# A change to a kernel

A Trainium2 kernel in Tile for eight cores. Each change is traced through the code before it is run; then its result is given, and at the end why.

## The inputs

From the reference program:

~~~python
kernel_name = 'mk_sandwich_d1_jaxref_r8_dd99a0'
~~~

The reference program's inputs, by name, type and shape, before any split over the cores:

~~~text
L0_attn_hidden_states: bfloat16 [16, 512, 128]
L0_attn_Wq: bfloat16 [128, 1024]
L0_attn_Wk: bfloat16 [128, 256]
L0_attn_Wv: bfloat16 [128, 256]
L0_attn_Wo: bfloat16 [1024, 128]
L0_attn_Wg1: bfloat16 [128, 16]
L0_attn_Wg2: bfloat16 [16, 256]
L0_attn_bg2: bfloat16 [256]
L0_attn_g_norm_weight: bfloat16 [64]
L0_ffn_router_w: bfloat16 [8, 128]
L0_ffn_router_b: bfloat16 [8]
L0_ffn_gate_w: bfloat16 [8, 512, 128]
L0_ffn_up_w: bfloat16 [8, 512, 128]
L0_ffn_down_w: bfloat16 [8, 128, 512]
~~~

## The kernel

This version passes the check below. Parts that the changes do not touch are left out, as marked.

~~~python
from concourse import mybir, bass
import concourse.tile as tile
DT = mybir.dt
F32, BF, H16, FR = DT.float32, DT.bfloat16, DT.float16, DT.float32r
AF = mybir.ActivationFunctionType
OP = mybir.AluOpType
PSUM = bass.MemoryType.PSUM
ALL = [list(range(8))]
def input_shard_spec():
    c = ("core_a", "core_b", "hbm")
    return {
        "L0_attn_hidden_states": (c, None, None),
# ... lines 13 to 16 left out
def kernel(tc, ins, outs):
    nc = tc.nc
    from contextlib import ExitStack
    with ExitStack() as st:
        P = lambda name, bufs=1, **kw: st.enter_context(tc.tile_pool(name=name, bufs=bufs, **kw))
        const = P("const")
        per = P("persist")
        wk = P("work", 2)
        ps = P("ps", 1, space=PSUM)
        dram = P("dram", 1, space=bass.MemoryType.DRAM)
        body(tc, nc, ins, outs, const, per, wk, ps, dram)
def nosync(tc, frm, to):
    tc.add_manual_dep(
        frm.ins, to.ins.name,
        mybir.DependencyInfo(mybir.DependencyClass.NoSync, mybir.DependencyReason.DATA),
        reason="act table order",
    )
def after(tc, frm, to):
    tc.add_manual_dep(
        frm.ins, to.ins.name,
        mybir.DependencyInfo(mybir.DependencyClass.Sync, mybir.DependencyReason.DATA),
        reason="scattered rows",
    )
def body(tc, nc, ins, outs, const, per, wk, ps, dram):
    V, G, S, T = nc.vector, nc.gpsimd, nc.scalar, nc.tensor
    out = outs[0]
    hs = ins["L0_attn_hidden_states"]
    x = per.tile([128, 2, 2, 2, 128], BF, name="x")
    xv = hs.rearrange("b (u p i) h -> u b p i h", u=2, i=2)
    wg1 = const.tile([128, 16], BF, name="wg1")
    wg2 = const.tile([17, 256], BF, name="wg2")
    wq0 = wk.tile([128, 1024], BF, tag="rq", bufs=1, name="wq0")
    wkk = const.tile([128, 256], BF, name="wkk")
    wv = const.tile([128, 256], BF, name="wv")
    wraw = wk.tile([128, 3, 4, 128], BF, tag="w3", bufs=1, name="wraw")
    gw, uw, dw = wraw[:, 0], wraw[:, 1], wraw[:, 2]
    wo = const.tile([128, 2, 4, 128], BF, name="wo")
    rw = const.tile([8, 128], BF, name="rw")
    rb = const.tile([128, 8], BF, name="rb")
    gnw = const.tile([16, 64], BF, name="gnw")
    L = nc.sync.dma_start
    for b in range(2):
        L(out=x[:, 0, b], in_=xv[0, b])
    L(out=wg1[:], in_=ins["L0_attn_Wg1"][:, :])
    L(out=wg2[0:16, :], in_=ins["L0_attn_Wg2"][:, :])
    L(out=wg2[16:17, :], in_=ins["L0_attn_bg2"][None, :])
    L(out=wkk[:], in_=ins["L0_attn_Wk"][:, :])
    L(out=wq0[:], in_=ins["L0_attn_Wq"][:, :])
    L(out=wv[:], in_=ins["L0_attn_Wv"][:, :])
    for b in range(2):
        L(out=x[:, 1, b], in_=xv[1, b])
    L(out=gw, in_=ins["L0_ffn_gate_w"][0].rearrange("(k p) h -> p k h", p=128))
    L(out=uw, in_=ins["L0_ffn_up_w"][0].rearrange("(k p) h -> p k h", p=128))
    L(out=dw, in_=ins["L0_ffn_down_w"][0].rearrange("h (k f) -> h k f", k=4))
    wo_v = ins["L0_attn_Wo"].rearrange("(p c j d) n -> c d p j n", p=2, c=2, j=4, d=64)
    L(out=gnw[:], in_=ins["L0_attn_g_norm_weight"][:].partition_broadcast(16))
    for c in range(2):
        for p in range(2):
            L(out=wo[c * 64:(c + 1) * 64, p], in_=wo_v[c, :, p])
    L(out=rw[:], in_=ins["L0_ffn_router_w"][:, :])
    L(out=rb[:], in_=ins["L0_ffn_router_b"][:].partition_broadcast(128))
    eps_cache = {}
    def cst(v, n=1):
        if (v, n) not in eps_cache:
            t = const.tile([128, n], F32, name=f"cst{len(eps_cache)}")
            V.memset(t[:], v)
            eps_cache[(v, n)] = t
        return eps_cache[(v, n)]
    cst(-0.5, 4)
    identh = const.tile([128, 128], H16, name="identh")
    V.memset(identh[:], 0.0)
    G.affine_select(out=identh[:], in_=identh[:], compare_op=OP.not_equal, fill=1.0, base=0,
                    pattern=[[-1, 128]], channel_multiplier=1)
    tri = const.tile([128, 132], BF, name="tri")
    V.memset(tri[:], 0.0)
    for ch in range(2):
        o = ch * 64
        V.memset(tri[o:o + 32, o:o + 64], 1.0 / 16)
        G.affine_select(out=tri[o:o + 32, o:o + 64], in_=tri[o:o + 32, o:o + 64], compare_op=OP.is_gt,
                        fill=0.0, base=0, pattern=[[-1, 64]], channel_multiplier=1)
        V.memset(tri[o + 32:o + 64, o:o + 64], -1.0 / 16)
        G.affine_select(out=tri[o + 32:o + 64, o:o + 64], in_=tri[o + 32:o + 64, o:o + 64], compare_op=OP.is_ge,
                        fill=0.0, base=-32, pattern=[[1, 64]], channel_multiplier=-1)
        V.memset(tri[o:o + 32, 128 + 2 * ch:129 + 2 * ch], -1.0 / 16)
        V.memset(tri[o + 32:o + 64, 129 + 2 * ch:130 + 2 * ch], -1.0 / 16)
    mask = const.tile([128, 64], BF, name="mask")
    V.memset(mask[:], 1.0)
    for c in range(2):
        m = mask[c * 64:(c + 1) * 64, :]
        G.affine_select(out=m, in_=m, compare_op=OP.is_ge, fill=0.0, base=0, pattern=[[1, 64]],
                        channel_multiplier=-1)
    zT = per.tile([17, 2, 512], H16, name="zT")
# ... lines 109 to 124 stand in the diff
        for c in range(2):
            S.activation(wq[:, p, :, c], wq0v[:, p, :, c], AF.Copy)
    bank = lambda tag, bufs, dt=F32, n=512: ps.tile([128, n], dt, tag=tag, bufs=bufs, name=tag)
    mm = lambda dt=F32, n=512: bank("mm", 2, dt, n)
    mo = lambda: bank("mo", 3)
    order = []
    def act_chain(*insts):
        for i in insts:
            if order:
                nosync(tc, i, order[-1])
            order.append(i)
        return insts[-1]
    def table(name):
        return act_chain(S.preload_act_table_set(name))
    table("natural_log_exp_and_others")
    NT = 15
    zero_disp = []
    disp = dram.tile([NT * 128, 128], H16, name="disp")
    ydr = dram.tile([NT * 128, 128], F32, name="ydr")
    ztile = const.tile([128, 128], H16, name="ztile")
    def ln_stats(src_aps, tag, pool):
        st6 = wk.tile([128, 4, 6], F32, tag="st6", name="st6")
        mv = wk.tile([128, 4, 2], F32, tag="mv" + tag, name="mv")
        for i, a in enumerate(src_aps):
            V.bn_stats(st6[:, i], a)
            V.bn_aggr(mv[:, i], st6[:, i])
        rs = wk.tile([128, 4], F32, tag="rs" + tag, name="rs")
        if pool:
            ve = wk.tile([128, 4], F32, tag="ve", name="ve")
            V.tensor_scalar(ve[:], mv[:, :, 1], 1e-5, None, OP.add)
            G.tensor_tensor(rs[:], ve[:], cst(-0.5, 4)[:], OP.pow)
        else:
            lnv = wk.tile([128, 4], F32, tag="ve", name="lnv")
            act_chain(S.activation(lnv[:], mv[:, :, 1], AF.Ln, bias=cst(1e-5)[:]),
                      S.activation(rs[:], lnv[:], AF.Exp, scale=-0.5))
        nm = wk.tile([128, 4], F32, tag="nm" + tag, name="nm")
        V.scalar_tensor_tensor(nm[:], mv[:, :, 0], -1.0, rs[:], OP.mult, OP.mult)
        return rs, nm
    xT = per.tile([128, 2, 512], H16, name="xT")
    qs = per.tile([128, 8, 2, 512], FR, name="qs")
    Es = {}
    Fds = {}
    sp = per.tile([128, 2, 4, 256], BF, name="sp")
    ABt = per.tile([128, 2, 2, 2, 4, 2], F32, name="ABt")
    wdec = per.tile([128, 2, 2, 8], F32, name="wdec")
    def pre(u, dt=F32, n=512):
        return bank("mo", 3, dt, n) if u else bank("mm", 2, dt, n)
# ... lines 172 to 178 stand in the diff
            T.transpose(pt[:, i * 128:(i + 1) * 128], xn[:, i], identh[:])
        V.tensor_copy(xT[:, u].rearrange("h (b p i) -> h b i p", b=2, i=2),
                      pt[:, 0:512].rearrange("h (b i p) -> h b i p", b=2, i=2))
        pz = pre(u)
        T.matmul(pz[0:16, :], wg1[:], xT[:, u], start=True, stop=True)
        V.tensor_copy(zT[0:16, u], pz[0:16, :])
    def gates(u):
        table("softplus")
        for h in range(2):
            pg = pre(u)
            for i in range(2):
                tkn = (h * 2 + i) * 128
                T.matmul(pg[:, i * 256:(i + 1) * 256], zT[:, u, tkn:tkn + 128], wg2[:], start=True, stop=True)
            act_chain(S.activation(sp[:, u, h * 2:h * 2 + 2].rearrange("p a b -> p (a b)"), pg[:], AF.Softplus,
                                   scale=-1.0))
# ... lines 194 to 200 stand in the diff
            for i in range(4):
# ... lines 202 to 208 stand in the diff
        o = 1 - u
        if u:
            V.tensor_tensor(ws[:, :, :, 0], ABt[:, 0, :, :, 3, 1], ABt[:, 1, :, :, 0, 0], OP.add)
# ... lines 212 to 272 stand in the diff
            for c in range(2):
                cs = slice(c * 64, (c + 1) * 64)
                G.affine_select(out=A[cs], in_=A[cs], compare_op=OP.is_ge, fill=0.0, base=0, pattern=[[0, 8], [1, 64]],
                                channel_multiplier=-1)
        if n < 7:
            pS = bank("pS", 1)
            if n > 0:
                T.matmul(pS[:, 0:256], identr[:], Sst[b][:].rearrange("p a b -> p (a b)"), start=True, stop=False,
                         skip_group_check=True)
# ... lines 282 to 288 stand in the diff
            if n > 0:
                T.matmul(po[:, p * 256:(p + 1) * 256], Sst[b][:, p], qs[:, p * 4:(p + 1) * 4, u, t0:t0 + 64],
                         start=False, stop=True)
        if n < 7:
            s2 = wk.tile([128, 2, 128], FR, tag=f"S{b}", name="s2")
            V.tensor_tensor(s2[:], pS[:, 0:256].rearrange("p (a b) -> p a b", a=2),
# ... lines 295 to 404 stand in the diff
        rank = pr[:, 0:32].rearrange("q (i e) -> q i e", e=8)
        cnt = pr[:, 32:40]
        for i in range(4):
            T.matmul(cnt, ones[:], Ms[:, i], start=(i == 0), stop=(i == 3))
        T.matmul(pr[:, 0:32], below[:], Ms[:].rearrange("q i e -> q (i e)"), start=True, stop=False,
                 skip_group_check=True)
        for d in range(1, 4):
            T.matmul(pr[:, d * 8:32], ones[:], Ms[:, 0:4 - d].rearrange("q i e -> q (i e)"), start=False, stop=True,
                     skip_group_check=True)
        t8 = wk.tile([128, 8, 4], F32, bufs=1, name="t8")
        V.tensor_tensor(t8[:], cnt[:, :, None].to_broadcast([128, 8, 4]),
                        iota128[:, None, :].to_broadcast([128, 8, 4]), OP.is_gt)
        nt = wk.tile([128, 8], F32, bufs=1, name="nt")
        V.tensor_reduce(nt[:], t8[:], mybir.AxisListType.X, OP.add)
        tb8 = wk.tile([128, 8, 8], F32, bufs=1, name="tb8")
        V.tensor_tensor(tb8[:], lt8[:], nt[:, None, :].to_broadcast([128, 8, 8]), OP.mult)
        base = wk.tile([128, 8], F32, bufs=1, name="base")
        V.tensor_reduce(base[:], tb8[:], mybir.AxisListType.X, OP.add)
        pos = wk.tile([128, 4, 8], F32, bufs=1, name="pos")
        V.scalar_tensor_tensor(pos[:], base[:, None, :].to_broadcast([128, 4, 8]), 128.0, rank, OP.mult, OP.add)
        sl3 = wk.tile([128, 2, 4, 8], F32, bufs=1, name="sl3")
        V.tensor_tensor(sl3[:], M[:], pos[:, None].to_broadcast([128, 2, 4, 8]), OP.mult)
        slf = wk.tile([128, 2, 4], F32, bufs=1, name="slf")
        V.tensor_reduce(slf[:], sl3[:], mybir.AxisListType.X, OP.add)
        slot = wk.tile([128, 2, 4], DT.int32, bufs=1, name="slot")
        V.tensor_copy(slot[:], slf[:])
# ... lines 431 to 437 stand in the diff
                after(tc, d, zero_disp[0])
                scat.append(d)
        ce = wk.tile([1, 8], F32, bufs=1, name="ce")
        V.tensor_tensor(ce[:], base[0:1], nt[0:1], OP.add)
        le = wk.tile([1, NT, 8], F32, bufs=1, name="le")
        V.tensor_tensor(le[:], ce[:, None, :].to_broadcast([1, NT, 8]), iota15[0:1, :, None].to_broadcast([1, NT, 8]),
                        OP.is_le)
        eid = wk.tile([1, NT], F32, bufs=1, name="eid")
# ... lines 446 to 455 stand in the diff
        ld = nc.sync.dma_start(out=xd[:], in_=disp.rearrange("(s p) h -> p s h", p=128))
        for d in scat:
            after(tc, ld, d)
        xdT = wk.tile([128, NT, 128], H16, tag="Fd", bufs=1, name="xdT")
        for t0 in (0, 8):
            m = min(8, NT - t0)
            pt = bank("mo", 3, H16, 1024)
            for t in range(m):
                T.transpose(pt[:, t * 128:(t + 1) * 128], xd[:, t0 + t], identh[:])
            V.tensor_copy(xdT[:, t0:t0 + m].rearrange("q t p -> q (t p)"), pt[:, 0:m * 128])
        for t in range(NT):
            if t % 4 == 0:
                m = min(4, NT - t)
                py = bank("ym", 1)
                ys = wk.tile([128, 4, 128], F32, tag="ys", name="ys")
            o = nc.values_load(eoff[0:1, t:t + 1], engines=[mybir.EngineType.PE], min_val=0, max_val=7 * 1536,
                               skip_runtime_bounds_check_because="clamped to 7 * 1536 above")
            pg = mo()
            for k in range(4):
                T.matmul(pg[:, k * 128:(k + 1) * 128], wallf[:, bass.ds(o + k * 128, 128)], xdT[:, t], start=True,
                         stop=True)
            pu = mo() if t % 2 else bank("pS", 1)
            for k in range(4):
                T.matmul(pu[:, k * 128:(k + 1) * 128], wallf[:, bass.ds(o + (512 + k * 128), 128)], xdT[:, t], start=True,
                         stop=True)
            sg = wk.tile([128, 512], BF, tag="sg", name="sg")
            act_chain(S.activation(sg[:], pg[:], AF.Silu))
            h = wk.tile([128, 512], BF, tag="h", name="h")
            V.tensor_tensor(h[:], pu[:], sg[:], OP.mult)
            for k in range(4):
                T.matmul(py[:, t % 4 * 128:(t % 4 + 1) * 128], h[:, k * 128:(k + 1) * 128],
                         wallf[:, bass.ds(o + (1024 + k * 128), 128)], start=(k == 0), stop=(k == 3))
            if t % 4 == m - 1:
                S.activation(ys[:, 0:m].rearrange("q a h -> q (a h)"), py[:, 0:m * 128], AF.Copy)
# ... lines 490 to 496 stand in the diff
            S.activation(acc[:, i], yg[:, 0, i], AF.Copy, scale=g[:, 0, i:i + 1])
            V.scalar_tensor_tensor(acc[:, i], yg[:, 1, i], g[:, 1, i:i + 1], acc[:, i], OP.mult, OP.add)
        return acc
    mine = per.tile([128, 2, 512], BF, name="mine")
    wall = per.tile([128, 8, 1536], BF, name="wall")
    wallf = wall[:].rearrange("q e f -> q (e f)")
    def expert(u, e, py):
        late = e >= 2
        pb = bank("pS", 1) if late else mm()
        T.matmul(pb[:], sele[:, e], wT[:], start=True, stop=True)
        wb = wk.tile([128, 512], H16, tag="wb", name="wb")
        S.activation(wb[:], pb[:], AF.Copy)
        xw = wk.tile([128, 512], H16, name="xw")
        V.tensor_tensor(xw[:], xfTs[u][:], wb[:], OP.mult)
        for k in range(4):
            pg = mo() if late else mm()
            T.matmul(pg[:], wall[:, e, k * 128:(k + 1) * 128], xfTs[u][:], start=True, stop=True)
            pu = mm()
            T.matmul(pu[:], wall[:, e, (4 + k) * 128:(5 + k) * 128], xw[:], start=True, stop=True)
            sg = wk.tile([128, 512], BF, name="sg")
            act_chain(S.activation(sg[:], pg[:], AF.Silu))
            h = wk.tile([128, 512], BF, name="h")
            V.tensor_tensor(h[:], pu[:], sg[:], OP.mult)
            for i in range(4):
                T.matmul(py[:, i * 128:(i + 1) * 128], h[:, i * 128:(i + 1) * 128],
                         wall[:, e, (8 + k) * 128:(9 + k) * 128],
                         start=(e == 0 and k == 0 and i == 0), stop=(e == 7 and k == 3), skip_group_check=True)
    ov = out.rearrange("(r b) (u p i) h -> u p (r b) (i h)", b=2, u=2, i=2)
    def finish(u, py):
        ya = [py[:, i] if u == 0 else py[:, i * 128:(i + 1) * 128] for i in range(4)]
        rs, nm = ln_stats(ya, "d", True)
        y2 = wk.tile([128, 4, 128], F32, tag="rq", bufs=1, name="y2")
        for i in range(4):
            S.activation(y2[:, i], ya[i], AF.Identity, scale=rs[:, i:i + 1],
                         bias=nm[:, i:i + 1])
        V.tensor_tensor(mine[:, u].rearrange("p (i h) -> p i h", i=4), y2[:], x1[:, u], OP.add)
        every = wk.tile([128, 8, 512], BF, tag="every", bufs=1, name="every")
        with tc.collective(replica_groups=ALL, shared_outs=[every[:]], sems=1) as cc:
            inc = cc.remote_dma_broadcast_einops(every[:], mine[:, u],
                                                 remote_sem=cc.sems[0], repeat="R p f -> S p R f")
            cc.wait_inc(cc.sems[0], inc, acquire=[every[:]])
        nc.sync.dma_start(out=ov[u], in_=every[:].rearrange("p r (b f) -> p (r b) f", b=2))
    front(0)
    gates(0)
    ident = const.tile([128, 128], BF, name="ident")
    G.tensor_copy(ident[:], identh[:])
    identr = const.tile([128, 128], FR, name="identr")
# ... lines 544 to 554 stand in the diff
        m = bd16[c * 64:(c + 1) * 64]
        G.affine_select(out=m, in_=m, compare_op=OP.is_equal, fill=0.0, base=-c, pattern=[[-2, 8], [1, 16]],
                        channel_multiplier=0)
    selg = const.tile([16, 8, 2, 64], H16, name="selg")
    G.affine_select(out=selg[:], in_=gnw[:, None, None, :].to_broadcast([16, 8, 2, 64]), compare_op=OP.is_equal,
                    fill=0.0, base=0, pattern=[[-2, 8], [-1, 2], [0, 64]], channel_multiplier=1)
    sele = const.tile([8, 8, 128], BF, name="sele")
    G.memset(sele[:], 1.0)
    G.affine_select(out=sele[:], in_=sele[:], compare_op=OP.is_equal, fill=0.0, base=0,
# ... lines 564 to 572 stand in the diff
    G.affine_select(out=below[:], in_=ones[:], compare_op=OP.is_gt, fill=0.0, base=0, pattern=[[1, 128]],
                    channel_multiplier=-1)
    iota128 = const.tile([128, 4], F32, name="iota128")
    G.iota(iota128[:], pattern=[[128, 4]], base=0, channel_multiplier=0, allow_small_or_imprecise_dtypes=True)
    iota15 = const.tile([128, NT], F32, name="iota15")
    G.iota(iota15[:], pattern=[[1, NT]], base=0, channel_multiplier=0, allow_small_or_imprecise_dtypes=True)
    lt8 = const.tile([128, 8, 8], F32, name="lt8")
    G.memset(lt8[:], 1.0)
    G.affine_select(out=lt8[:], in_=lt8[:], compare_op=OP.is_gt, fill=0.0, base=0, pattern=[[1, 8], [-1, 8]],
# ... lines 582 to 587 stand in the diff
        for k in range(4):
            T.transpose(pt[:, k * 128:(k + 1) * 128], src[:, k], ident[:])
        V.tensor_copy(wmine[:, g * 4:(g + 1) * 4, :].rearrange("p a b -> p (a b)"), pt[:, 0:512])
    rwT = const.tile([128, 8], BF, name="rwT")
    pt = bank("mo", 3, BF, 1024)
    T.transpose(pt[:, 0:8], rw[:], ident[0:8, 0:8])
    V.tensor_copy(rwT[:], pt[:, 0:8])
    with tc.collective(replica_groups=ALL, shared_outs=[wall[:]], sems=1) as cc:
# ... lines 596 to 618 stand in the diff
        expert(1, e, py1)
    finish(1, py1)
~~~

## The check

Each version is built for the chip and then run in the instruction-level simulator with its race detector on. The run must end, and the outputs must be finite and agree with the reference within bounds. A version can fail by a data race, a semaphore race, a deadlock, NaN or inf, wrong values, a read of memory that it has not written, or a refusal by the build. The simulator fills memory that was never written with NaN and refuses most reads of bytes that still belong to an earlier tile. Tile gives a tile its slot at its first write; tiles of one tag take their slots in the order in which the code first writes them, while other ready work may be reordered; a deadlock over slots is found when the kernel is built. The race detector takes semaphore waits and drains, with what follows from them, as order. Queue order serves between TensorE's matmuls and transposes, except in the row-tile case below; on another engine it does not order a compute instruction's write after an earlier compute instruction's read, whatever the distance. It also counts as data races, when nothing orders them, two engines on one PSUM bank and 32-partition quadrant, reads included; two matmuls from different row tiles of one tiling mode into one bank and quadrant; and two Pool instructions in which different Q7 cores both read or both write the same 16 partitions, the cores being counted from each operand's start partition. A wait on an engine's compute instruction covers its earlier compute instructions. Most reads of SBUF or PSUM bytes last written under another tensor's name are refused, padding included.

## Change 1, to the kernel above

~~~diff
--- before.py
+++ after.py
@@ -109,16 +109,16 @@
     V.memset(zT[:], 1.0)
     zf = cst(0.0)
     vbd = per.tile([128, 16, 2, 128], H16, name="vbd")
-    kbd = per.tile([128, 16, 2, 128], FR, name="kbd")
-    kbv = kbd[:].rearrange("q (b n) p d -> q b n p d", b=2)
+    kbd = per.tile([128, 2, 2, 2, 4, 128], FR, name="kbd")
     vbv = vbd[:].rearrange("q (b n) p d -> q b n p d", b=2)
     def zero_fill(u):
         for c in range(2):
             cs = slice((1 - c) * 64, (2 - c) * 64)
             for b in range(2):
-                for dst in (kbv, vbv):
-                    G.tensor_copy(dst[cs, b, u * 4:(u + 1) * 4, :, c * 64:(c + 1) * 64].rearrange("q a p d -> q (a p) d"),
-                                  zf[cs, :, None].to_broadcast([64, 8, 64]))
+                dc = slice(c * 64, (c + 1) * 64)
+                for dst in (kbd[cs, b, u, :, :, dc].rearrange("q p n d -> q (p n) d"),
+                            vbv[cs, b, u * 4:(u + 1) * 4, :, dc].rearrange("q n p d -> q (n p) d")):
+                    G.tensor_copy(dst, zf[cs, :, None].to_broadcast([64, 8, 64]))
     wq = const.tile([128, 2, 4, 2, 64], BF, name="wq")
     wq0v = wq0[:].rearrange("h (p c j d) -> h p j c d", p=2, c=2, j=4)
     for p in range(2):
@@ -172,7 +172,7 @@
     def front(u):
         xs = [x[:, u, i // 2, i % 2] for i in range(4)]
         rs, nm = ln_stats(xs, "a", False)
-        xn = wk.tile([128, 4, 128], H16, tag="xf", name="xn")
+        xn = wk.tile([128, 4, 128], H16, tag="xf", bufs=1, name="xn")
         pt = pre(u, H16, 1024)
         for i in range(4):
             V.tensor_scalar(xn[:, i], xs[i], rs[:, i:i + 1], nm[:, i:i + 1], OP.mult, OP.add)
@@ -194,7 +194,7 @@
         table("natural_log_exp_and_others")
     def decay(u):
         Es[u] = wk.tile([128, 2, 512], F32, tag="E", bufs=2, name="E")
-        Fds[u] = wk.tile([128, 2, 512], F32, tag="Fd", bufs=1, name="Fd")
+        Fds[u] = wk.tile([128, 2, 2, 256], F32, tag="Fd", bufs=1, name="Fd")
         pab = bank("ym", 1) if u else bank("pS", 1)
         for p in range(2):
             pb = pre(u)
@@ -202,7 +202,7 @@
                 l = sp[:, u, i, p * 128:(p + 1) * 128]
                 T.matmul(pb[:, i * 128:(i + 1) * 128], l, tri[:, 0:128], start=True, stop=True)
                 T.matmul(pab[:, p * 16 + i * 4:p * 16 + i * 4 + 4], l, tri[:, 128:132], start=True, stop=True)
-            act_chain(S.activation(Fds[u][:, p], pb[:], AF.Exp, scale=-1.0),
+            act_chain(S.activation(Fds[u][:, :, p], pb[:].rearrange("q (b t) -> q b t", b=2), AF.Exp, scale=-1.0),
                       S.activation(Es[u][:, p], pb[:], AF.Exp))
         V.tensor_copy(ABt[:, u].rearrange("q p b n t -> q (p b n t)"), pab[:, 0:32])
         ws = wk.tile([128, 2, 2, 4], F32, name="ws")
@@ -212,61 +212,67 @@
         V.tensor_tensor(ws[:, :, :, 1:4], ABt[:, u, :, :, 0:3, 1], ABt[:, u, :, :, 1:4, 0], OP.add)
         act_chain(S.activation(wdec[:, :, :, u * 4 - u:u * 4 + 3], ws[:, :, :, o:4], AF.Exp))
     kt = per.tile([128, 2, 7, 2, 128], BF, name="kt")
-    def proj(u):
+    def proj(u, b):
+        bs = slice(b * 256, (b + 1) * 256)
+        pk = pre(u)
         for p in range(2):
-            pk = pre(u)
-            T.matmul(pk[:], wkk[:, p * 128:(p + 1) * 128], xT[:, u], start=True, stop=True)
-            for c in range(2):
-                cs = slice(c * 64, (c + 1) * 64)
-                for b in range(2):
-                    V.scalar_tensor_tensor(
-                        kbv[cs, b, u * 4:(u + 1) * 4, p, c * 64:(c + 1) * 64],
-                        pk[cs, b * 256:(b + 1) * 256].rearrange("q (n s) -> q n s", s=64), 0.0,
-                        Fds[u][cs, p, b * 256:(b + 1) * 256].rearrange("q (n s) -> q n s", s=64), OP.max, OP.mult)
-        for b in range(2):
-            pv = pre(u)
-            for i in range(2):
-                t0 = b * 256 + i * 128
-                T.matmul(pv[:, i * 256:(i + 1) * 256], xT[:, u, t0:t0 + 128], wv[:], start=True, stop=True)
-            for r in range(2):
-                for c in range(2):
-                    S.activation(vbv[c * 64:(c + 1) * 64, b, u * 4 + r:u * 4 + 4:2, :, c * 64:(c + 1) * 64],
-                                 pv[r * 64:(r + 1) * 64, :].rearrange("q (n p c v) -> q n p c v", n=2, p=2, c=2)[:, :, :, c],
-                                 AF.Copy, scale=0.125)
-        for b in range(2):
-            for i in range(2):
-                n0 = u * 4 + i * 2
-                m = min(2, 7 - n0)
-                pt = pre(u, FR, 512)
-                for n in range(m):
-                    for p in range(2):
-                        T.transpose(pt[:, n * 256 + p * 128:n * 256 + (p + 1) * 128], kbd[:, b * 8 + n0 + n, p], identr[:])
-                S.activation(kt[:, b, n0:n0 + m].rearrange("q n p d -> q (n p d)"), pt[:, 0:m * 256].bitcast(F32), AF.Copy)
+            T.matmul(pk[:, p * 256:(p + 1) * 256], wkk[:, p * 128:(p + 1) * 128], xT[:, u, bs], start=True, stop=True)
+        for c in range(2):
+            cs = slice(c * 64, (c + 1) * 64)
+            V.scalar_tensor_tensor(
+                kbd[cs, b, u, :, :, c * 64:(c + 1) * 64].rearrange("q p n d -> q (p n) d"),
+                pk[cs, :].rearrange("q (a s) -> q a s", s=64), 0.0,
+                Fds[u][cs, b].rearrange("q p (n s) -> q (p n) s", s=64), OP.max, OP.mult)
         for p in range(2):
-            for j in range(4):
+            for jj in range(2):
                 pq = pre(u)
-                T.matmul(pq[:], wq[:, p, j].rearrange("h c d -> h (c d)"), xT[:, u], start=True, stop=True)
-                if j == 3 or (u and j == 1):
+                for j in range(2):
+                    T.matmul(pq[:, j * 256:(j + 1) * 256], wq[:, p, jj * 2 + j].rearrange("h c d -> h (c d)"),
+                             xT[:, u, bs], start=True, stop=True)
+                dst = qs[:, p * 4 + jj * 2:p * 4 + jj * 2 + 2, u, bs]
+                ev = Es[u][:, p, bs][:, None, :].to_broadcast([128, 2, 256])
+                if jj == 1 and (u or p):
                     rq = wk.tile([128, 512], F32, tag="rq", bufs=1, name="rq")
                     S.activation(rq[:], pq[:], AF.Relu)
-                    G.tensor_tensor(qs[:, p * 4 + j, u], rq[:], Es[u][:, p], OP.mult)
+                    G.tensor_tensor(dst, rq[:].rearrange("q (j t) -> q j t", j=2), ev, OP.mult)
                 else:
-                    V.scalar_tensor_tensor(qs[:, p * 4 + j, u], pq[:], 0.0, Es[u][:, p], OP.max, OP.mult)
+                    V.scalar_tensor_tensor(dst, pq[:].rearrange("q (j t) -> q j t", j=2), 0.0, ev, OP.max, OP.mult)
+        pv = pre(u)
+        for i in range(2):
+            t0 = b * 256 + i * 128
+            T.matmul(pv[:, i * 256:(i + 1) * 256], xT[:, u, t0:t0 + 128], wv[:], start=True, stop=True)
+        for r in range(2):
+            for c in range(2):
+                S.activation(vbv[c * 64:(c + 1) * 64, b, u * 4 + r:u * 4 + 4:2, :, c * 64:(c + 1) * 64],
+                             pv[r * 64:(r + 1) * 64, :].rearrange("q (n p c v) -> q n p c v", n=2, p=2, c=2)[:, :, :, c],
+                             AF.Copy, scale=0.125)
+        for i in range(2):
+            n0 = u * 4 + i * 2
+            m = min(2, 7 - n0)
+            pt = pre(u, FR, 512)
+            for n in range(m):
+                for p in range(2):
+                    T.transpose(pt[:, n * 256 + p * 128:n * 256 + (p + 1) * 128], kbd[:, b, u, p, n0 % 4 + n], identr[:])
+            S.activation(kt[:, b, n0:n0 + m].rearrange("q n p d -> q (n p d)"), pt[:, 0:m * 256].bitcast(F32), AF.Copy)
+    kt = per.tile([128, 2, 7, 2, 128], BF, name="kt")
     O = per.tile([128, 8, 2, 512], H16, name="O")
-    sq = per.tile([128, 8, 512], BF, name="sq")
-    rT = per.tile([16, 2, 512], H16, name="rT")
+    sqs = {}
     Sst = [None, None]
     def gla_chunk(b, n):
         ch = b * 8 + n
         u = n // 4
-        t0 = b * 256 + (n % 4) * 64
+        t1 = (n % 4) * 64
+        t0 = b * 256 + t1
+        if n % 4 == 0:
+            sqs[u, b] = wk.tile([128, 8, 256], BF, tag="sq", name="sq")
+        sq = sqs[u, b][:, :, t1:t1 + 64]
         pa = mm()
         for p in range(2):
-            T.matmul(pa[:, p * 256:(p + 1) * 256], kbd[:, ch, p], qs[:, p * 4:(p + 1) * 4, u, t0:t0 + 64],
+            T.matmul(pa[:, p * 256:(p + 1) * 256], kbd[:, b, u, p, n % 4], qs[:, p * 4:(p + 1) * 4, u, t0:t0 + 64],
                      start=True, stop=True)
         A = wk.tile([128, 8, 64], H16, name="A")
         pav = pa[:].rearrange("p (a t) -> p a t", t=64)
-        if b == 0:
+        if n % 2 == 0:
             V.tensor_tensor(A[:], pav, mask[:, None, :].to_broadcast([128, 8, 64]), OP.mult)
         else:
             S.activation(A[:], pav, AF.Copy)
@@ -282,7 +288,7 @@
             for p in range(2):
                 T.matmul(pS[:, p * 128:(p + 1) * 128], kt[:, b, n, p], vbd[:, ch, p], start=(n == 0), stop=True,
                          skip_group_check=True)
-        po = bank("pO", 1) if u or b else bank("ym", 1)
+        po = bank("pO", 1)
         for p in range(2):
             T.matmul(po[:, p * 256:(p + 1) * 256], vbd[:, ch, p], A[:, p * 4:(p + 1) * 4, :],
                      start=True, stop=(n == 0))
@@ -295,110 +301,121 @@
                             wdec[:, :, b, n][:, :, None].to_broadcast([128, 2, 128]), OP.mult)
             Sst[b] = s2
         S.activation(O[:, :, u, t0:t0 + 64], po[:].rearrange("p (a t) -> p a t", t=64), AF.Copy)
-        if b == 0 or n % 4 == 3:
-            V.tensor_tensor(sq[:, :, t0:t0 + 64], O[:, :, u, t0:t0 + 64], O[:, :, u, t0:t0 + 64], OP.mult)
-        else:
-            G.tensor_tensor(sq[:, :, t0:t0 + 64], O[:, :, u, t0:t0 + 64], O[:, :, u, t0:t0 + 64], OP.mult)
+        (V if n % 2 else G).tensor_tensor(sq, O[:, :, u, t0:t0 + 64], O[:, :, u, t0:t0 + 64], OP.mult)
     x1 = per.tile([128, 2, 4, 128], F32, name="x1")
-    silu_table = []
-    r1s = []
+    def ch(u, b, dt=F32, n=512):
+        return bank("mm", 2, dt, n) if u and b else bank("mo", 3, dt, n)
+    Ons = {}
+    def rms(u, b):
+        bs = slice(b * 256, (b + 1) * 256)
+        sq = sqs[u, b]
+        pr = ch(u, b)
+        for a in range(8):
+            T.matmul(pr[0:16, 0:256], bd16[:, a], sq[:, a], start=(a == 0), stop=(a == 7))
+        lnr = wk.tile([16, 256], F32, tag="lnr", bufs=1, name="lnr")
+        rT = wk.tile([16, 256], H16, tag="rT", name="rT")
+        exps(S.activation(lnr[:], pr[0:16, 0:256], AF.Ln, bias=cst(1e-6)[0:16]))
+        exps(S.activation(rT[:], lnr[:], AF.Exp, scale=-0.5))
+        On = Ons[u, b] = wk.tile([128, 8, 256], H16, tag="On", name="On")
+        for g in range(4):
+            pb = ch(u, b)
+            for a in range(2):
+                T.matmul(pb[:, a * 256:(a + 1) * 256], selg[:, g * 2 + a].rearrange("p a b -> p (a b)"), rT[:],
+                         start=True, stop=True)
+            pbv = pb
+            if g % 2:
+                pbv = wk.tile([128, 512], H16, tag="wb", name="rbc")
+                S.activation(pbv[:], pb[:], AF.Copy)
+            V.tensor_tensor(On[:, g * 2:g * 2 + 2], pbv[:].rearrange("q (a t) -> q a t", a=2),
+                            O[:, g * 2:g * 2 + 2, u, bs], OP.mult)
     set6 = []
-    On = per.tile([128, 8, 512], H16, name="On")
-    def ch(u, dt=F32, n=512):
-        return bank("mm", 2, dt, n) if u else bank("mo", 3, dt, n)
-    def rms(u, h, nh):
-        w = 256 // nh
-        cols = lambda t: t.rearrange("q (b t) -> q b t", b=2)[:, :, h * w:(h + 1) * w]
-        colsa = lambda t: t.rearrange("q a (b t) -> q a b t", b=2)[:, :, :, h * w:(h + 1) * w]
-        pr = ch(u)
-        pr2 = pr[0:16, 0:2 * w].rearrange("q (b t) -> q b t", b=2)
-        for a in range(8):
-            T.matmul(pr2, bd16[:, a], cols(sq[:, a]), start=(a == 0), stop=(a == 7))
-        lnr = wk.tile([16, 2, w], F32, tag="y1", bufs=1, name="lnr")
-        r1 = S.activation(lnr[:], pr2, AF.Ln, bias=cst(1e-6)[0:16])
-        r2 = S.activation(cols(rT[:, u]), lnr[:], AF.Exp, scale=-0.5)
-        if u == 0:
-            act_chain(r1, r2)
-        else:
-            nosync(tc, r1, set6[-1])
-            r1s.append(r2)
-        for g in range(8 // nh):
-            pb = ch(u)
-            pbv = pb[:].rearrange("q (a b t) -> q a b t", a=nh, b=2)
-            for a in range(nh):
-                T.matmul(pbv[:, a], selg[:, g * nh + a].rearrange("p a b -> p (a b)"), cols(rT[:, u]), start=True,
-                         stop=True)
-            if g % 2:
-                rbc = wk.tile([128, 512], H16, tag="wb", name="rbc")
-                S.activation(rbc[:], pb[:], AF.Copy)
-                pbv = rbc[:].rearrange("q (a b t) -> q a b t", a=nh, b=2)
-            V.tensor_tensor(colsa(On[:, g * nh:(g + 1) * nh]), pbv, colsa(O[:, g * nh:(g + 1) * nh, u]), OP.mult)
-    def attn_out(u):
-        py = bank("pO", 1) if u else bank("ym", 1)
-        for i in range(4):
-            c0 = (i // 2) * 256 + i % 2
+    def exps(inst):
+        nosync(tc, inst, set6[0])
+        set6.append(inst)
+        return inst
+    def ln2(src, tag):
+        st6 = wk.tile([128, 2, 6], F32, tag="st6" + tag, name="st6")
+        mv = wk.tile([128, 2, 2], F32, tag="mv" + tag, name="mv")
+        for i, a in enumerate(src):
+            V.bn_stats(st6[:, i], a)
+            V.bn_aggr(mv[:, i], st6[:, i])
+        lnv = wk.tile([128, 2], F32, tag="lv" + tag, name="lnv")
+        rs = wk.tile([128, 2], F32, tag="rs" + tag, name="rs")
+        exps(S.activation(lnv[:], mv[:, :, 1], AF.Ln, bias=cst(1e-5)[:]))
+        exps(S.activation(rs[:], lnv[:], AF.Exp, scale=-0.5))
+        nm = wk.tile([128, 2], F32, tag="nm" + tag, name="nm")
+        V.scalar_tensor_tensor(nm[:], mv[:, :, 0], -1.0, rs[:], OP.mult, OP.mult)
+        return rs, nm
+    def attn_out(u, b):
+        On = Ons[u, b]
+        py = bank("pO", 1) if u and b else bank("ym", 1)
+        for i in range(2):
             for a in range(8):
-                T.matmul(py[:, i * 128:(i + 1) * 128], On[:, a, c0:c0 + 255:2], wo[:, a // 4, a % 4],
+                T.matmul(py[:, i * 128:(i + 1) * 128], On[:, a, i:i + 255:2], wo[:, a // 4, a % 4],
                          start=(a == 0), stop=(a == 7))
-        rs, nm = ln_stats([py[:, i * 128:(i + 1) * 128] for i in range(4)], "b", u == 1)
-        y1 = wk.tile([128, 4, 128], F32, tag="y1", bufs=1, name="y1")
-        for i in range(4):
-            V.tensor_scalar(y1[:, i], x[:, u, i // 2, i % 2], nm[:, i:i + 1], None, OP.add)
-        for i in range(4):
-            V.scalar_tensor_tensor(x1[:, u, i], py[:, i * 128:(i + 1) * 128], rs[:, i:i + 1], y1[:, i], OP.mult, OP.add)
+        rs, nm = ln2([py[:, i * 128:(i + 1) * 128] for i in range(2)], "e")
+        y1 = wk.tile([128, 2, 128], F32, tag="y1b", bufs=1, name="y1")
+        for i in range(2):
+            V.tensor_scalar(y1[:, i], x[:, u, b, i], nm[:, i:i + 1], None, OP.add)
+        for i in range(2):
+            V.scalar_tensor_tensor(x1[:, u, b * 2 + i], py[:, i * 128:(i + 1) * 128], rs[:, i:i + 1], y1[:, i], OP.mult,
+                                   OP.add)
     xfTs = {}
     wT = per.tile([8, 512], BF, name="wT")
-    def router(u):
-        rs, nm = ln_stats([x1[:, u, i] for i in range(4)], "c", u == 1)
-        xf = wk.tile([128, 4, 128], H16, tag="xf", name="xf")
-        pt = ch(u, H16, 1024)
-        for i in range(4):
-            V.tensor_scalar(xf[:, i], x1[:, u, i], rs[:, i:i + 1], nm[:, i:i + 1], OP.mult, OP.add)
+    M = per.tile([128, 2, 4, 8], BF, name="M")
+    gx = per.tile([128, 2, 4], F32, name="gx")
+    xfs = []
+    def router(u, b):
+        rs, nm = ln2([x1[:, u, b * 2 + i] for i in range(2)], "c")
+        xf = wk.tile([128, 2, 128], H16, tag=f"xfu{u}", name="xf")
+        pt = ch(u, b, H16, 1024)
+        for i in range(2):
+            V.tensor_scalar(xf[:, i], x1[:, u, b * 2 + i], rs[:, i:i + 1], nm[:, i:i + 1], OP.mult, OP.add)
             T.transpose(pt[:, i * 128:(i + 1) * 128], xf[:, i], identh[:])
-        xfT = xfTs[u] = wk.tile([128, 512], H16, tag="xfT", bufs=1, name="xfT")
-        V.tensor_copy(xfT[:], pt[:, 0:512])
-        pl = ch(u)
-        for i in range(4):
+        if b == 0:
+            xfTs[u] = wk.tile([128, 512], H16, tag="xfT", bufs=1, name="xfT")
+        xfT = xfTs[u][:, b * 256:(b + 1) * 256]
+        V.tensor_copy(xfT, pt[:, 0:256])
+        pl = ch(u, b)
+        for i in range(2):
             T.matmul(pl[:, i * 8:(i + 1) * 8], xfT[:, i * 128:(i + 1) * 128], rwT[:], start=True, stop=True)
-        lg = wk.tile([128, 4, 8], F32, name="lg")
-        V.tensor_tensor(lg[:], pl[:, 0:32].rearrange("p (a b) -> p a b", b=8),
-                        rb[:, None, :].to_broadcast([128, 4, 8]), OP.add)
-        m8 = wk.tile([128, 4, 8], F32, name="m8")
-        i8 = wk.tile([128, 4, 8], DT.uint32, name="i8")
-        for i in range(4):
+        lg = wk.tile([128, 2, 8], F32, name="lg")
+        V.tensor_tensor(lg[:], pl[:, 0:16].rearrange("p (a b) -> p a b", b=8),
+                        rb[:, None, :].to_broadcast([128, 2, 8]), OP.add)
+        m8 = wk.tile([128, 2, 8], F32, name="m8")
+        i8 = wk.tile([128, 2, 8], DT.uint32, name="i8")
+        for i in range(2):
             V.max(m8[:, i], lg[:, i])
             V.max_index(i8[:, i], m8[:, i], lg[:, i])
-        if8 = wk.tile([128, 4, 2], F32, name="if8")
+        if8 = wk.tile([128, 2, 2], F32, name="if8")
         V.tensor_copy(if8[:], i8[:, :, 0:2])
-        df = wk.tile([128, 4], F32, name="df")
+        df = wk.tile([128, 2], F32, name="df")
+        V.tensor_tensor(df[:], m8[:, :, 1], m8[:, :, 0], OP.subtract)
+        ex = wk.tile([128, 2], F32, name="ex")
+        exps(S.activation(ex[:], df[:], AF.Exp))
+        g = gx[:, :, b * 2:b * 2 + 2] if u == 0 else wk.tile([128, 2, 2], F32, name="g")[:]
+        den = wk.tile([128, 2], F32, name="den")
+        V.tensor_scalar(den[:], ex[:], 1.0, None, OP.add)
+        V.reciprocal(g[:, 0], den[:])
+        V.tensor_tensor(g[:, 1], ex[:], g[:, 0], OP.mult)
         if u == 0:
-            V.tensor_tensor(df[:], m8[:, :, 1], m8[:, :, 0], OP.subtract)
-            return dispatch(xf, df, if8)
-        V.tensor_tensor(df[:], m8[:, :, 0], m8[:, :, 1], OP.subtract)
-        th = wk.tile([128, 4], F32, name="th")
-        tb = silu_table[-1]
-        nosync(tc, S.activation(th[:], df[:], AF.Tanh, scale=0.5), tb)
-        g = wk.tile([128, 4, 2], F32, name="g")
-        V.tensor_scalar(g[:, :, 0], th[:], 0.5, 0.5, OP.mult, OP.add)
-        V.tensor_scalar(g[:, :, 1], th[:], -0.5, 0.5, OP.mult, OP.add)
-        w2 = wk.tile([128, 2, 4, 8], F32, name="w2")
+            xfs.append(xf)
+            for k in range(2):
+                V.tensor_tensor(M[:, k, b * 2:b * 2 + 2], iota8[:, None, :].to_broadcast([128, 2, 8]),
+                                if8[:, :, k][:, :, None].to_broadcast([128, 2, 8]), OP.is_equal)
+            return
+        w2 = wk.tile([128, 2, 2, 8], F32, name="w2")
         for k in range(2):
-            V.tensor_tensor(w2[:, k], iota8[:, None, :].to_broadcast([128, 4, 8]),
-                            if8[:, :, k][:, :, None].to_broadcast([128, 4, 8]), OP.is_equal)
-            V.tensor_tensor(w2[:, k], w2[:, k], g[:, :, k][:, :, None].to_broadcast([128, 4, 8]), OP.mult)
-        w = wk.tile([128, 4, 8], BF, name="w")
+            V.tensor_tensor(w2[:, k], iota8[:, None, :].to_broadcast([128, 2, 8]),
+                            if8[:, :, k][:, :, None].to_broadcast([128, 2, 8]), OP.is_equal)
+            V.tensor_tensor(w2[:, k], w2[:, k], g[:, k][:, :, None].to_broadcast([128, 2, 8]), OP.mult)
+        w = wk.tile([128, 2, 8], BF, name="w")
         V.tensor_tensor(w[:], w2[:, 0], w2[:, 1], OP.add)
-        pw = ch(u, BF, 1024)
-        for i in range(4):
+        pw = ch(u, b, BF, 1024)
+        for i in range(2):
             T.transpose(pw[0:8, i * 128:(i + 1) * 128], w[:, i], ident[:])
-        V.tensor_copy(wT[:], pw[0:8, 0:512])
-    def dispatch(xf, df, if8):
-        ex = wk.tile([128, 4], F32, name="ex")
-        act_chain(S.activation(ex[:], df[:], AF.Exp))
-        M = wk.tile([128, 2, 4, 8], BF, bufs=1, name="M")
-        for k in range(2):
-            V.tensor_tensor(M[:, k], iota8[:, None, :].to_broadcast([128, 4, 8]),
-                            if8[:, :, k][:, :, None].to_broadcast([128, 4, 8]), OP.is_equal)
+        V.tensor_copy(wT[:, b * 256:(b + 1) * 256], pw[0:8, 0:256])
+    def dispatch():
         Ms = wk.tile([128, 4, 8], BF, bufs=1, name="Ms")
         V.tensor_tensor(Ms[:], M[:, 0], M[:, 1], OP.add)
         pr = mo()
@@ -431,7 +448,7 @@
         scat = []
         for i in range(4):
             for k in range(2):
-                d = G.indirect_dma_start(disp[:], bass.IndirectOffsetOnAxis(ap=slot[:, k, i:i + 1], axis=0), xf[:, i],
+                d = G.indirect_dma_start(disp[:], bass.IndirectOffsetOnAxis(ap=slot[:, k, i:i + 1], axis=0), xfs[i // 2][:, i % 2],
                                          None)
                 for e in scat:
                     tc.declare_no_dep(d.ins, e.ins, reason="every slot is written by one token")
@@ -446,10 +463,7 @@
         V.tensor_reduce(eid[:], le[:], mybir.AxisListType.X, OP.add)
         eoff = wk.tile([1, NT], DT.int32, bufs=1, name="eoff")
         V.tensor_scalar(eoff[:], eid[:], 7.0, 1536.0, OP.min, OP.mult)
-        g = wk.tile([128, 2, 4], F32, bufs=1, name="g0")
-        V.tensor_scalar(g[:, 1], ex[:], 1.0, None, OP.add)
-        V.reciprocal(g[:, 0], g[:, 1])
-        V.tensor_tensor(g[:, 1], ex[:], g[:, 0], OP.mult)
+        g = gx
         return slot, eoff, g, scat
     def sparse_moe(slot, eoff, g, scat):
         xd = wk.tile([128, NT, 128], H16, tag="w3", bufs=1, name="xd")
@@ -490,7 +504,7 @@
                 nc.sync.dma_start(out=ydr[(t - m + 1) * 128:(t + 1) * 128, :].rearrange("(s p) h -> p s h", p=128),
                                   in_=ys[:, 0:m])
         yg = wk.tile([128, 2, 4, 128], F32, tag="E", bufs=2, name="yg")
-        acc = wk.tile([128, 4, 128], F32, tag="y1", bufs=1, name="acc")
+        acc = wk.tile([128, 4, 128], F32, tag="ys", name="acc")
         for i in range(4):
             for k in range(2):
                 G.indirect_dma_start(yg[:, k, i], None, ydr[:], bass.IndirectOffsetOnAxis(ap=slot[:, k, i:i + 1], axis=0))
@@ -544,11 +558,17 @@
     G.tensor_copy(identr[:], identh[:])
     decay(0)
     zero_fill(0)
-    proj(0)
+    proj(0, 0)
     front(1)
+    for n in range(4):
+        gla_chunk(0, n)
+    proj(0, 1)
     gates(1)
     decay(1)
+    set6.append(order[-1])
     zero_fill(1)
+    for n in range(4):
+        gla_chunk(1, n)
     bd16 = const.tile([128, 8, 16], BF, name="bd16")
     G.memset(bd16[:], 1.0 / 64)
     for c in range(2):
@@ -564,9 +584,6 @@
                     pattern=[[-1, 8], [0, 128]], channel_multiplier=1)
     iota8 = const.tile([128, 8], F32, name="iota8")
     G.iota(iota8[:], pattern=[[1, 8]], base=0, channel_multiplier=0, allow_small_or_imprecise_dtypes=True)
-    for n in range(2):
-        for b in range(2):
-            gla_chunk(b, n)
     ones = const.tile([128, 128], BF, name="ones")
     G.memset(ones[:], 1.0)
     below = const.tile([128, 128], BF, name="below")
@@ -582,6 +599,8 @@
                     channel_multiplier=0)
     G.memset(ztile[:], 0.0)
     zero_disp.append(nc.sync.dma_start(out=disp.rearrange("(s p) h -> p s h", p=128), in_=ztile[:, None, :].to_broadcast([128, NT, 128])))
+    rms(0, 0)
+    proj(1, 0)
     wmine = per.tile([128, 12, 128], BF, name="wmine")
     for g, src in enumerate((gw, uw, dw)):
         pt = bank("mo", 3, BF, 1024)
@@ -596,23 +615,26 @@
         inc = cc.remote_dma_broadcast_einops(wall[:], wmine[:].rearrange("p a b -> p (a b)"),
                                              remote_sem=cc.sems[0], repeat="R p f -> S p R f")
         cc.wait_inc(cc.sems[0], inc, acquire=[wall[:]])
-    proj(1)
-    for n in range(2, 4):
-        for b in range(2):
-            gla_chunk(b, n)
-    set6.append(order[-1])
-    rms(0, 0, 2)
-    rms(0, 1, 2)
     for n in range(4, 8):
-        for b in range(2):
-            gla_chunk(b, n)
-    attn_out(0)
-    rms(1, 0, 1)
-    plan = router(0)
-    act_chain(r1s[-1])
-    silu_table.append(table("silu_and_others"))
-    attn_out(1)
-    router(1)
+        gla_chunk(0, n)
+    rms(0, 1)
+    proj(1, 1)
+    attn_out(0, 0)
+    for n in range(4, 8):
+        gla_chunk(1, n)
+    attn_out(0, 1)
+    router(0, 0)
+    router(0, 1)
+    plan = dispatch()
+    rms(1, 0)
+    attn_out(1, 0)
+    rms(1, 1)
+    router(1, 0)
+    attn_out(1, 1)
+    router(1, 1)
+    tb = table("silu_and_others")
+    for i in set6[1:]:
+        nosync(tc, tb, i)
     finish(0, sparse_moe(*plan))
     py1 = bank("pO", 1)
     for e in range(8):
~~~

### Trace

1. Hunks in order.
- 109: `kbd` becomes `[128, 2, 2, 2, 4, 128]`, indexed b, u, p, n, d. `zero_fill` uses new slices.
- 172: `xn` gets one buffer of tag "xf".
- 194 and 202: `Fds[u]` becomes `[128, b, p, 256]`, and its Exp writes through a (b t) view.
- 212: `proj(u, b)` handles one batch; `kt` is allocated a second time; `sq` becomes a work tile per (u, b); the choice of engine goes by `n % 2`.
- 282 and 295: `po` is always bank "pO"; `sq` is squared on V or G.
- From 295: `rms`, `attn_out` and `router` run per (u, b); `exps` replaces the chain; `ln2` is new; `M` and `gx` are persistent; `dispatch` takes no arguments.
- 431, 446, 490: the scatter reads `xfs`; `g = gx`; `acc` uses tag "ys".
- 544 to the end: the call order changes. `gla_chunk(0, 0..3)` now comes before `proj(0, 1)`, `gates(1)` and `decay(1)`.

2. `kbd` layout. For fixed b, u, `kbd[cs, b, u, :, :, dc]` has p step 512 and n step 128, so (p n) merges to 8 steps of 128. `pk` is filled at `p * 256` with 256 tokens, so its 64-wide block a is p*4+n. `Fds[u][cs, b]` has p step 256 and n step 64, which gives the same order. All three operands are [64, 8, 64] and start at partition 0 or 64. One tensor input is in PSUM, within the one that VectorE may take. Data fills rows c with columns c; `zero_fill` writes rows 1-c with columns c; together they cover each 128x128 block before the transposes read it.

3. `Fds` write. `pb` holds i = 0..3 at `i * 128`, with b = i // 2, so its (b t) view has b step 256. Destination `Fds[u][:, :, p]` is [128, 2, 256], equal in shape. Last trip of the transposes: u=1, n0=6, m=min(2, 1)=1, index `n0 % 4 + n` = 2, within 4.

4. The second `kt`. Is the first tile holding a slot for ever? `proj` and `gla_chunk` resolve `kt` when called, after the second assignment. The first is never written, and a slot is given at first write, so it takes none.

5. `qs`. `pq` has heads jj*2 and jj*2+1 at columns 0 and 256. `dst` is [128, 2, 256] and `ev` repeats E over the two heads. With `jj == 1 and (u or p)` the product runs on G from `rq` in SBUF, so GpSimd does not touch PSUM. Both forms cover all eight heads for `bs`.

6. The moved calls. New order: `decay(0)`, `zero_fill(0)`, `proj(0, 0)`, `front(1)`, `gla_chunk(0, 0)` to `gla_chunk(0, 3)`, `proj(0, 1)`, `gates(1)`, `decay(1)`. What does a chunk read? kbd, qs, vbd and kt for b=0, u=0 are all written by `zero_fill(0)` and `proj(0, 0)`. There is also the decay: `if n < 7:` leads to `V.tensor_tensor(s2[:], pS..., wdec[:, :, b, n]..., OP.mult)`.

7. Who writes `wdec[:, :, 0, n]`? Only `S.activation(wdec[:, :, :, u * 4 - u:u * 4 + 3], ws[:, :, :, o:4], AF.Exp)` is seen, with `o = 1 - u`.
- u=0: slice 0:3, from `ws[..., 1:4]`. Columns 0, 1, 2 are written in `decay(0)`.
- u=1: slice 3:7, from `ws[..., 0:4]`. Columns 3 to 6 are written in `decay(1)`.
Column 3 needs `ABt[:, 1, :, :, 0, 0]`, the first chunk of half 1, so `decay(0)` cannot form it.

8. Chunks against columns:
- `gla_chunk(0, 0)`: n=0, column 0, written.
- `gla_chunk(0, 2)`: n=2, column 2, written.
- `gla_chunk(0, 3)`: n=3, 3 < 7, so `s2` is formed with `wdec[:, :, 0, 3]`, and `decay(1)` has not been called.
Can reordering rescue it? Dependencies follow the traced order: the read at n=3 is recorded first, and the later Exp into 3:7 is a write after that read, so it waits for the read. No edge makes the read wait for the Exp. The tile already has its slot from `decay(0)`, so the slot does not hold back the read.

9. Could those bytes have been written some other way? `wdec` is `per.tile([128, 2, 2, 8], F32, name="wdec")` with no memset in the printed lines. Lines 115 to 124 and 172 to 208 are shown by the diff or print nothing on `wdec`, and the stretches still left out belong to other functions or constants. In the former order every chunk came after `decay(1)`, so column 3 was filled in time. Now the multiply takes never-written bytes, filled with NaN, on all 128 partitions and both p. `s2` becomes `Sst[0]`, which `gla_chunk(0, 4)` feeds to matmuls for state and output, so the value is used.

10. Remaining places. Tag "sq" has two buffers: (0,0) is read by `rms(0, 0)` before `gla_chunk(0, 4)` writes (1,0), and (0,1) by `rms(0, 1)` before `gla_chunk(1, 4)`. Tag "On": `attn_out(0, 0)` and `(0, 1)` precede `rms(1, 0)`. Tag "Fd", one buffer: half 0 is last read in `proj(0, 1)`, before `decay(1)`. The two `xfu0` tiles fill two buffers until the scatter. No slot cycle appears.

11. ACT tables. `set6[0]` is the Exp that ends `decay(1)`, after `gates(1)` has put back the log and exp set. Each `exps` instruction follows it, and `tb` follows them all, so Ln and Exp run under the right set. The Trainium skill's page on ScalarE says a function missing from the active set gives wrong results without a fault, which a load put before every activation that needs one normally prevents; these edges save table switches here.

12. PSUM. `attn_out(1, 1)` takes "pO" after the last chunk, and `py1` follows. `attn_out(0, b)` and `(1, 0)` take "ym" before `sparse_moe` does. The tags sum to 2+3+1+1+1 = 8 banks. Space: `sq` and `On` keep 8192 bytes each in total, `xf` grows by 1024, `rT` shrinks by 1024, and the y1 tag's 2048 becomes `y1b` 1024 plus `lnr` 1024; growth is small.

13. Weighing. One fault was found, and it is met on every schedule: `gla_chunk(0, 3)` multiplies by `wdec[:, :, 0, 3]`, whose only writer is the later `decay(1)`. Nothing certain is met ahead of it. Since the bytes are NaN fill, the symptom could also be reported as a NaN on the way; the event itself is a read of memory never written. The forecast is that the simulator stops at this read.

Verdict before the run: it reads memory that it has not written, or goes out of bounds (chance of passing: 3 in 100).

### Result

The version read memory that it had not written, or went out of bounds.

~~~text
concourse.bass_interp.WorkerFailure: Worker process crashed during simulation: 1 (exit code 1), 2 (exit code 1), 3 (exit code 1), 4 (exit code 1), 5 (exit code 1), 6 (exit code 1), 7 (exit code 1), 8 (exit code 1)
Worker 1 raised RuntimeError: Attempt to read data for sbuf tensor wdec_183 (id: 31) accessed memory that's uninitialized
(The other workers' errors are in this exception's `raised`, and on stderr.)
~~~

## Why change 1 failed

Another version passed the same check. Against the failing version (the hunks that bear on the fault; 3 others are left out):

~~~diff
--- before.py
+++ after.py
@@ -258,7 +259,13 @@
     O = per.tile([128, 8, 2, 512], H16, name="O")
     sqs = {}
     Sst = [None, None]
+    def carry(b, n, src):
+        s2 = wk.tile([128, 2, 128], FR, tag=f"S{b}", name="s2")
+        V.tensor_tensor(s2[:], src, wdec[:, :, b, n][:, :, None].to_broadcast([128, 2, 128]), OP.mult)
+        Sst[b] = s2
     def gla_chunk(b, n):
+        if n == 4:
+            carry(b, 3, Sst[b][:])
         ch = b * 8 + n
         u = n // 4
         t1 = (n % 4) * 64
@@ -296,10 +303,11 @@
                 T.matmul(po[:, p * 256:(p + 1) * 256], Sst[b][:, p], qs[:, p * 4:(p + 1) * 4, u, t0:t0 + 64],
                          start=False, stop=True)
         if n < 7:
-            s2 = wk.tile([128, 2, 128], FR, tag=f"S{b}", name="s2")
-            V.tensor_tensor(s2[:], pS[:, 0:256].rearrange("p (a b) -> p a b", a=2),
-                            wdec[:, :, b, n][:, :, None].to_broadcast([128, 2, 128]), OP.mult)
-            Sst[b] = s2
+            if n == 3:
+                Sst[b] = wk.tile([128, 2, 128], F32, tag=f"Sr{b}", bufs=1, name="sraw")
+                S.activation(Sst[b][:].rearrange("p a b -> p (a b)"), pS[:, 0:256], AF.Copy)
+            else:
+                carry(b, n, pS[:, 0:256].rearrange("p (a b) -> p a b", a=2))
         S.activation(O[:, :, u, t0:t0 + 64], po[:].rearrange("p (a t) -> p a t", t=64), AF.Copy)
         (V if n % 2 else G).tensor_tensor(sq, O[:, :, u, t0:t0 + 64], O[:, :, u, t0:t0 + 64], OP.mult)
     x1 = per.tile([128, 2, 4, 128], F32, name="x1")
~~~

The multiply for b=0, n=3 now reads column 3 of `wdec` before that column's only writer has run. `decay(0)` writes `wdec[:, :, :, u * 4 - u:u * 4 + 3]` as columns 0:3, and `decay(1)` writes 3:7. Column 3 adds `ABt[:, 0, :, :, 3, 1]` and `ABt[:, 1, :, :, 0, 0]`, so it needs half 1. The change calls `gla_chunk(0, n)` for n = 0..3 before `gates(1)` and `decay(1)`. At n=3, `if n < 7:` still forms `s2` from `wdec[:, :, b, n]`.

The message names `wdec_183` as uninitialized but no instruction. The printed code reads `wdec` only in this `V.tensor_tensor`, and b=0, n=3 is its only trip that comes before the write of its column. For b=1 the chunks follow `decay(1)`. In the kernel before the change the same multiply stood, protected because both decays came before any chunk.

The repair saves the raw `pS` in `sraw` at n=3. `carry(b, 3, Sst[b][:])` scales it when `gla_chunk(b, 4)` begins, after `decay(1)`. That cures the fault, since the state is decayed with the real factor before chunk 4 uses it.

The deciding rule, with which the message agrees, is that dependencies follow the traced order, so a later write cannot feed an earlier read. A chip would be harmed too (not run): the multiply would take whatever those SBUF bytes held, and chunk 4 consumes the result.

The trace in hindsight. The forecast was right. Steps 7 and 8 decided it: columns 0:3 and 3:7 of `wdec`, against `gla_chunk(0, 3)` called before `decay(1)`. 

Step 9 rested partly on left-out lines, "belong to other functions or constants"; the message settles that doubt, since no unseen line had filled those bytes. Three hunks of the passing version are not printed, so its pass bears out the closures of steps 10 and 12 only as far as those hunks leave that code alone, and for the build and the simulator only. The trace named no second fault.

To carry over. When a change moves calls so that a loop starts before a later setup call, list for each trip which indices of a buffer filled in parts it reads, and which call writes each index. Boundary entries that combine two halves deserve the first look.
